# Causal sign-based attention, layer normalisation and capacity-limited expert feed-forward with routing

A Trainium2 kernel in raw Bass, and a series of changes to it. Each change is traced through the code, then its result is given.

The kernel takes four sequences of 2048 tokens of width 256 and works in groups of 512 tokens, four groups a sequence. In the attention phase SP loads `x`, PE turns the signs of the first sequence and SP's transposing DMAs those of the later ones, PE computes scores in PSUM banks 0 to 3, ACT, DVE and Pool split scores and values into high and low parts, and PE sums the products. Pool computes the signed values and the normalisation factors, and scatters the row and number of each token that has a slot into the DRAM buffer `expert_rows`. The second phase walks through 32 experts of 320 slots each: rows are loaded and turned, passed through gate, up and down products, combined, normalised, and stored by token number from `ids`. Every engine has its own program, and explicit semaphore counts order all of them.

## The inputs

The reference program's inputs, by name, type and shape:

~~~text
L0_attn_x: float32 [4, 2048, 256]
L0_attn_bv_q: float32 [256]
L0_attn_bv_k: float32 [256]
L0_attn_bv_v: float32 [256]
L0_ffn_w_router: float32 [256, 32]
L0_ffn_w_gate: float32 [32, 256, 256]
L0_ffn_w_up: float32 [32, 256, 256]
L0_ffn_w_down: float32 [32, 256, 256]
~~~

## The kernel

This version passes the check below. Parts that the changes do not touch are left out, as marked.

~~~python
from contextlib import ExitStack
import numpy as np
import concourse.bass as bass
from concourse import mybir
ALU = mybir.AluOpType
ACT = mybir.ActivationFunctionType
AX_X = mybir.AxisListType.X
F32 = mybir.dt.float32
F32R = mybir.dt.float32r
BF16 = mybir.dt.bfloat16
U32 = mybir.dt.uint32
P = 128
EPS = 1e-5
MASKED = -30000.0
SKIP = 65536.0
NOBODY = 1 << 20
GT = 4
GQ = GT * P
WRING = 5
SB = 4
PV = SB
SUM = {0: (4, 4), 1: (13, 13), 2: (23, 24), 3: (40, 40)}
STATS = {3: 1, 0: 6, 1: 17, 2: 25}
NORM = {3: (6, 6, 7, 7), 0: (10, 11, 11, 11), 1: (21, 22, 23, 23), 2: (30, 31, 31, 32)}
TURN = {3: 5, 0: 11, 1: 20, 2: 29}
COPY = {3: 9, 0: 14, 1: 23, 2: 33}
ROUTE = {3: 6, 0: 12, 1: 24, 2: 30}
LCOPY = {3: 9, 0: 16, 1: 28, 2: 34}
LTURN = {3: 6, 0: 13, 1: 26, 2: 31}
PICK = {3: 9, 0: 16, 1: 29, 2: 33}
COUNT = {3: 8, 0: 17, 1: 28, 2: 34}
EXPS = {3: 14, 0: 18, 1: 31, 2: 35}
PLACE = {3: 11, 0: 20, 1: 30, 2: 38}
GATE = {3: (14, 15), 0: (18, 19), 1: (30, 30), 2: (37, 39)}
AHEAD = (0, 1)
SIGN = {2: 0, 3: 17, 0: 25, 1: 37}
PREP = {2: 6, 3: 17, 0: 35, 1: 36}
QUERY = {2: 7, 3: 20, 0: 26, 1: 39}
KEY = {1: (1, 3), 2: (8, 10), 3: (24, 24), 0: (31, 33)}
VHIGH = {2: 13, 3: 26, 0: 34, 1: 39}
def kernel_body(nc, x, bv_q, bv_k, bv_v, w_router, w_gate, w_up, w_down, out):
    B, T, D = x.shape
    E, _, F = w_gate.shape
    NT = B * T // P
    NG = T // GQ
    DC, FC = D // P, F // P
    N_TOK = B * T
    CAP = -(-5 * N_TOK // (4 * E))
    ROW = D + 2
    CT = -(-CAP // P)
    CFULL = CAP // P
    CREST = CAP - CFULL * P
    SLOTS = E * CAP
    ZR = 2
    assert NG == 4 and DC == 2 and FC == 2 and NT == 64 and CREST > 0 and E == 32
    STEPS = [(g, j) for g in range(NG) for j in range(GT * g + GT)]
    OFF = [0, 4, 12, 24]
    NS = len(STEPS)
    END = [OFF[g] + GT * g + GT for g in range(NG)]
    U = 4
    assert (E - 4) % U == 0
    out_rows = out.rearrange("b t d -> (b t) d")
    buf = nc.dram_tensor("expert_rows", [SLOTS, ROW], F32)
    buf_rows = buf.ap()
    with ExitStack() as ctx:
        def sb(name, shape, dt):
            return ctx.enter_context(nc.sbuf_tensor(name, shape, dt))
        def sem(name):
            return ctx.enter_context(nc.semaphore(name))
        ps = ctx.enter_context(nc.psum_tensor("ps", [P, 8, 512], F32))
# ... lines 71 to 84 left out
        spare = sb("spare", [P, 1], F32)
        xall = sb("xall", [P, NT, D], F32)
        v_hl = sb("v_hl", [P, 2, T // P, D], F32R)
        sgn = sb("sgn", [P, DC, GT, P], BF16)
        q_t = sb("q_t", [P, NG, DC, GQ], BF16)
        k_t = sb("k_t", [P, DC, T], BF16)
        a_buf = sb("a_buf", [P, 2 * FC * CAP], F32)
        hl_ring = sb("hl_ring", [P, 2, WRING, GQ], F32R)
        res_even = sb("res", [P, GT, D], F32)
        stats = sb("stats", [P, 2, GT, 6], F32)
        mv = sb("mv", [P, GT, 2], F32)
        small = sb("small", [P, 8, GT], F32)
        xrow = sb("xrow", [P, 2, GT, ROW], F32)
# ... lines 98 to 110 left out
        WK = 5
        w_h, w_l = (v_hl[:, n, 0:WK * 3, :].rearrange("p (s k) f -> p s k f", s=3) for n in range(2))
        r_flat = hl_ring[:, :, :, :].rearrange("p a r t -> p (a r t)")
        XN = DC * 2 * CAP
        x_h, x_l = (r_flat[:, n * 2 * XN:(n + 1) * 2 * XN].rearrange("p (s k t) -> p s k t", s=2, t=2 * CAP)
                    for n in range(2))
        HN = FC * CAP
        act_s = a_buf[:, 0:HN].rearrange("p (k t) -> p k t", k=FC)
        act_h = a_buf[:, HN:2 * HN].rearrange("p (s t) -> p s t", s=2)
        act_r = sb("act_r", [P, 2, 2, CAP + CREST], F32R)
        xs = sb("xs", [P, U, CT, ROW], F32)
        zero = xs[:, 0, :, :].rearrange("p a w -> p (a w)")[:, 0:ZR * ROW]
        RO = CT * ROW
        res_odd = xs[:, :, :, :].rearrange("p s t w -> p (s t w)")[:, RO:RO + GT * D]\
            .rearrange("p (i d) -> p i d", d=D)
        res = (res_even, res_odd)
        z = sb("z", [P, 2, CT, D], F32)
        v_f32 = z[:, :, :, :].rearrange("p a t d -> p (a t) d")[:, 0:GT, :]
        zst = sb("zst", [P, CT, 6], F32)
        zmv = sb("zmv", [P, 2, CT, 2], F32)
        zrs = sb("zrs", [P, 2, 4, CT], F32)
        zq = sb("zq", [P, 5, CT], F32)
        ids = sb("ids", [P, U, CT], U32)
        o_s = alone[:, :, 0:CT, :]
        x_in = [sem(f"x_in{q}") for q in range(NG)]
        bvec_in = sem("bvec_in")
        bv_row_in = sem("bv_row_in")
        w_r_in = sem("w_r_in")
        zero_step = sem("zero_step")
# ... lines 140 to 151 left out
        vh_ready = sem("vh_ready")
        v_ready = sem("v_ready")
        sgn_turned = sem("sgn_turned")
        qt_ready = sem("qt_ready")
        qt_in = sem("qt_in")
        kt_ready = sem("kt_ready")
        scores_ready = sem("scores_ready")
        a_ready = sem("a_ready")
        ah_ready = sem("ah_ready")
        al_ready = sem("al_ready")
        pv_done = sem("pv_done")
        res_ready = sem("res_ready")
        stats_step = sem("stats_step")
# ... lines 165 to 206 left out
        zmv_clear = sem("zmv_clear")
        zmv_ready = sem("zmv_ready")
        zr_step = sem("zr_step")
        zrs_ready = sem("zrs_ready")
        zq_step = sem("zq_step")
        root_ready = sem("root_ready")
        ids_half = sem("ids_half")
        ids_ready = sem("ids_ready")
        os_ready = sem("os_ready")
        os_out = [sem(f"os_out{i}") for i in range(2)]
        def atleast(eng, s, value, settle=False):
            if isinstance(value, int) and value <= 0:
                return
            if settle and not isinstance(value, int):
                value = eng.to_reg(value)
                eng.wait_ge(consts, 10)
            eng.wait_ge(s, value)
        block = ctx.enter_context(nc.Block())
        M0, M1 = 6, 7
        RN = 8
        logits = ps[:, M0, 0:GT * E].rearrange("p (i e) -> p i e", e=E)
        own_pos, over = (ps[:, M0, (GT + n) * E:(GT + n) * E + GT] for n in range(2))
        def x1_by_act(G, tiles):
            return G * GT + (min(tiles, GT // 2) if isinstance(G, int) and G == B * NG - 1 else tiles)
        def tiles_of(e):
            return range(CFULL + e % 2)
        def tiles_to(e):
            return (2 * CFULL + 1) * (e // 2) + CFULL * (e % 2)
        def turned_cols(e):
            return (e % 2) * CAP, (e % 2) * CAP + CAP
        def tile_cols(e, t):
            if t == CFULL:
                return (0, CREST) if e % 2 else (CFULL * P, CAP)
            lo = t * P + (e % 2) * CREST
            return lo, lo + P
        def pair_tile_cols(e, t):
            if t == CFULL:
                return (0, P) if e % 2 else (CFULL * P, CFULL * P + P)
            lo = t * P + (e % 2) * P
            return lo, lo + P
        def own_cols(e):
            return (e % 2) * CREST, (e % 2) * CREST + CAP
        def cols(k):
# ... lines 250 to 252 left out
        def _(sp):
            def load_x(b, q):
                src = x[b, q * GQ:(q + 1) * GQ, :].rearrange("(i p) d -> p i d", p=P)
                sp.dma_start(xall[:, bass.ds(b * (T // P) + GT * q, GT), :], src).then_inc(x_in[q], 16)
            load_x(0, 0)
            sp.dma_start(bv_row[:, :], bv_v.partition_broadcast(P)).then_inc(bv_row_in, 16)
            for n, v in enumerate((bv_q, bv_k)):
                sp.dma_start(bvec[:, n, :], v.rearrange("(c p) -> p c", p=P),
                             allow_slow_non_contiguous=True).then_inc(bvec_in, 16)
            load_x(0, 1)
            sp.dma_start(w_r[:, :, :], w_router.rearrange("(c p) e -> p c e", p=P)).then_inc(w_r_in, 16)
            for q in range(2, NG):
                load_x(0, q)
            sp.wait_ge(zero_step, 3)
            zrows = buf_rows.rearrange("(n p r) w -> n p (r w)", p=P, r=ZR)
            for n in range(SLOTS // (P * ZR)):
                sp.dma_start(zrows[n], zero).then_inc(zero_out, 16)
            def store_alone(G, par):
                atleast(sp, alone_ready, G + 1)
                dst = out_rows[bass.ds(G * GQ, GQ), :].rearrange("(i p) d -> p i d", p=P)
                sp.dma_start(dst, alone[:, par, :, :]).then_inc(alone_out[par], 16)
            def turn_signs(b, q):
                sp.wait_ge(sgn_ready, b * NG + q + 1)
                sp.wait_ge(scores_ready, (b - 1) * NS + min(NS, OFF[3] + GT * q + GT))
                sp.dma_start(q_t[:, q, :, :].rearrange("p c (i t) -> p (c i) t", t=P),
                             sgn[:, :, :, :].rearrange("p c i d -> p (c i d)"), transpose=True).then_inc(qt_in, 16)
            def next_x(b, q):
                sp.wait_ge(v_ready, (b - 1) * NG + q + 1)
                sp.wait_ge(sgn_ready, (b - 1) * NG + q + 1)
                load_x(b, q)
            for b in range(1, B):
                G = (b - 1) * NG
# ... lines 285 to 301 left out
            def load_raw(e, s):
                for n, w in enumerate((w_gate, w_up, w_down)):
                    sp.dma_start(raw[:, s, 2 * n:2 * n + 2, :],
                                 w[e].rearrange("(c p) f -> p c f", p=P)).then_inc(raw_in[s], 16)
            def load_xs(e):
                rows = buf_rows[e * CAP:e * CAP + CFULL * P, :]
                sp.dma_start(xs[:, e % U, 0:CFULL, :], rows.rearrange("(i p) w -> p i w", p=P))\
                    .then_inc(xs_in[e % U], 16)
            def load_rest(m):
                for h in range(2):
                    e = 2 * m + h
                    sp.dma_start(xs[h * CREST:(h + 1) * CREST, m % U, CFULL, :],
                                 buf_rows[e * CAP + CFULL * P:(e + 1) * CAP, :]).then_inc(rest_in[m % U], 16)
            last = (B - 1) * NG
            for s in range(U):
                sp.wait_ge(res_ready, 6 * (s + 1))
                load_raw(s, s)
            for q in range(NG - 1):
                store_alone(last + q, q % 2)
            for par in range(2):
                sp.wait_ge(scattered[par], 16 * GT * B * NG // 2)
            load_xs(0)
            load_xs(1)
            store_alone(last + NG - 1, (NG - 1) % 2)
            load_xs(2)
            load_rest(1)
            load_xs(3)
            load_rest(2)
            load_rest(3)
            for e in range(E - U):
                sp.wait_ge(z_step, tiles_to(e + 1))
                sp.wait_ge(ids_ready, e + 1)
                load_xs(e + U)
                if e % 2 and e // 2 + U < E // 2:
                    load_rest(e // 2 + U)
                sp.wait_ge(wh_ready, e + 1)
                sp.wait_ge(wl_ready, e + 1)
                sp.wait_ge(y_done, (e + 1) * CT)
                load_raw(e + U, e % U)
            for par in range(2):
                sp.wait_ge(alone_out[par], 16 * B * NG // 2)
        @block.gpsimd
        def _(pool):
            g_ = nc.gpsimd
            g_.memset(zero, 0.0).then_inc(zero_step, 1)
            pool.wait_ge(zero_step, 1)
# ... lines 348 to 369 left out
            def values_signed(b, q):
                atleast(pool, x_in[q], (b + 1) * 16, settle=True)
                atleast(pool, v_ready, b * NG + q, settle=True)
                g_.tensor_tensor(v_f32, xall[:, bass.ds(b * (T // P) + GT * q, GT), :],
                                 bv_row[:, :].unsqueeze(1).broadcast_to([P, GT, D]), ALU.mult).then_inc(vs_ready, 1)
            def values_low(b, q):
                sl = slice(GT * q, GT * q + GT)
                atleast(pool, vh_ready, b * NG + q + 1, settle=True)
                g_.tensor_tensor(v_hl[:, 1, sl, :], v_f32, v_hl[:, 0, sl, :].bitcast(F32), ALU.subtract)\
                    .then_inc(v_ready, 1)
            def rstd(G, par):
                atleast(pool, mv_ready, (G + 1) * GT, settle=True)
                atleast(pool, alone_ready, G, settle=True)
                base = G * RN
                atleast(pool, x1_ready, G * GT, settle=True)
                var = mv[:, :, 1]
                g_.tensor_scalar(small[:, 0, :], var, EPS, None, ALU.add).then_inc(rstd_step, 1)
                g_.tensor_tensor(small[:, 6, :], mv[:, :, 0], mone[:, :], ALU.mult).then_inc(rstd_step, 1)
                atleast(pool, rstd_step, base + 2, settle=True)
                g_.tensor_tensor(small[:, 1, :], small[:, 0, :], mhalf[:, :], ALU.pow).then_inc(rstd_step, 1)
                atleast(pool, rstd_step, base + 3, settle=True)
                g_.tensor_tensor(small[:, 7, :], small[:, 6, :], small[:, 1, :], ALU.mult).then_inc(rstd_step, 1)
                g_.tensor_tensor(small[:, 2, :], var, small[:, 1, :], ALU.mult).then_inc(rstd_step, 1)
                atleast(pool, rstd_step, base + 5, settle=True)
                g_.tensor_tensor(small[:, 3, :], small[:, 2, :], small[:, 1, :], ALU.mult).then_inc(rstd_step, 1)
                atleast(pool, rstd_step, base + 6, settle=True)
                g_.tensor_scalar(small[:, 4, :], small[:, 3, :], EPS / 4, None, ALU.add).then_inc(rstd_step, 1)
                atleast(pool, rstd_step, base + 7, settle=True)
                g_.tensor_tensor(small[:, 5, :], small[:, 4, :], mhalf[:, :], ALU.pow).then_inc(rstd_step, 1)
            def rows_alone(G, half, par):
                atleast(pool, rstd_step, G * RN + RN, settle=True)
                atleast(pool, x1_ready, x1_by_act(G, GT), settle=True)
                atleast(pool, alone_out[par], half * 16, settle=True)
                g_.tensor_tensor(alone[:, par, :, :], xrow[:, par, :, 0:D],
                                 small[:, 5, :].unsqueeze(2).broadcast_to([P, GT, D]), ALU.mult)\
                    .then_inc(alone_ready, 1)
            def token_numbers(G, par):
                g_.tensor_copy(xrow[:, par, :, D + 1].bitcast(U32), tok[:, :]).then_inc(tok_step, 1)
                atleast(pool, tok_step, G * 2 + 1, settle=True)
                g_.tensor_scalar(tok[:, :], tok[:, :], float(GQ), None, ALU.add).then_inc(tok_step, 1)
                atleast(pool, tok_step, G * 2 + 2, settle=True)
            def scatter(G, par):
                atleast(pool, gate_ready, G + 1, settle=True)
                atleast(pool, slot_ready, G + 1, settle=True)
                for i in range(GT):
                    g_.indirect_dma_start(
                        out=buf_rows, out_offset=bass.IndirectOffsetOnAxis(ap=slot[:, par, i:i + 1], axis=0),
                        in_=xrow[:, par, i, :], in_offset=None, bounds_check=SLOTS - 1,
                        oob_is_err=False).then_inc(scattered[par], 16)
            def batch(b, first, last):
                n = b * NG
                if not first:
                    rstd(n - 1, 1)
                    rows_alone(n - 1, 2 * b - 1, 1)
                    token_numbers(n - 1, 1)
                rstd(n, 0)
                values_signed(b, 2)
                values_low(b, 2)
                rows_alone(n, 2 * b, 0)
                token_numbers(n, 0)
                if not first:
                    scatter(n - 1, 1)
                rstd(n + 1, 1)
                values_signed(b, 3)
                if first:
                    pool.wait_ge(zero_out, 16 * (SLOTS // (P * ZR)))
                rows_alone(n + 1, 2 * b, 1)
                token_numbers(n + 1, 1)
                scatter(n, 0)
                rstd(n + 2, 0)
                values_low(b, 3)
                if not last:
                    values_signed(b + 1, 0)
                rows_alone(n + 2, 2 * b + 1, 0)
                token_numbers(n + 2, 0)
                scatter(n + 1, 1)
                if not last:
                    values_low(b + 1, 0)
                    values_signed(b + 1, 1)
                if not last:
                    scatter(n + 2, 0)
                    values_low(b + 1, 1)
            pool.wait_ge(consts, 10)
            pool.wait_ge(bv_row_ready, 1)
            pool.wait_ge(x_in[0], 16)
            g_.tensor_tensor(v_f32[:, 0:1, :], xall[:, 0:1, :], bv_row[:, :].unsqueeze(1), ALU.mult)\
                .then_inc(vs_first, 1)
            g_.tensor_tensor(v_f32[:, 1:GT, :], xall[:, 1:GT, :],
                             bv_row[:, :].unsqueeze(1).broadcast_to([P, GT - 1, D]), ALU.mult).then_inc(vs_ready, 1)
            pool.wait_ge(v_first, 1)
            pool.wait_ge(v_ready, 1)
            values_signed(0, 1)
            values_low(0, 1)
            batch(0, True, False)
            for b in range(1, B - 1):
                batch(b, False, False)
            batch(B - 1, False, True)
            last = (B - 1) * NG
            def numbers(R, n):
                e, p = R * U + n, n % 2
                pool.wait_ge(xs_in[e % U], 16 * (e // U + 1))
                atleast(pool, os_out[p], 16 * (CFULL + p) * (e // 2 - 1))
                g_.tensor_copy(ids[:, e % U, 0:CFULL], xs[:, e % U, 0:CFULL, D + 1].bitcast(U32)).then_inc(ids_half, 1)
                if p == 1:
                    m = e // 2
                    pool.wait_ge(rest_in[m % U], 32 * (m // U + 1))
                    g_.tensor_copy(ids[:, e % U, CFULL:CT], xs[:, m % U, CFULL:CT, D + 1].bitcast(U32))\
                        .then_inc(ids_half, 1)
                pool.wait_ge(ids_half, 3 * (e // 2) + 1 + 2 * p)
                pool.sem_inc(ids_ready, 1)
            def second_rstd(R, n):
                e, p = R * U + n, n % 2
                ct = CFULL + p
                pool.wait_ge(zmv_ready, tiles_to(e + 1))
                g_.tensor_scalar(zrs[:, p, 0, 0:ct], zmv[:, p, 0:ct, 1], EPS / 4, None, ALU.add).then_inc(zr_step, 1)
                g_.tensor_tensor(zrs[:, p, 3, 0:ct], zmv[:, p, 0:ct, 0], mone[:, 0:ct], ALU.mult).then_inc(zr_step, 1)
                pool.wait_ge(zr_step, 3 * e + 2)
                g_.tensor_tensor(zrs[:, p, 1, 0:ct], zrs[:, p, 0, 0:ct], mhalf[:, 0:ct], ALU.pow)\
                    .then_inc(zr_step, 1)
                pool.wait_ge(zr_step, 3 * e + 3)
                g_.tensor_tensor(zrs[:, p, 2, 0:ct], zrs[:, p, 3, 0:ct], zrs[:, p, 1, 0:ct], ALU.mult)\
                    .then_inc(zrs_ready, 1)
            def store(R, n, tiles):
                e, p = R * U + n, n % 2
                pool.wait_ge(ids_ready, e + 1)
                for t in tiles:
                    pool.wait_ge(os_ready, tiles_to(e) + t + 1)
                    g_.indirect_dma_start(
                        out=out_rows, out_offset=bass.IndirectOffsetOnAxis(ap=ids[:, e % U, t:t + 1], axis=0),
                        in_=o_s[:, p, t, :], in_offset=None, bounds_check=N_TOK - 1,
                        oob_is_err=False).then_inc(os_out[p], 16)
            rstd(last + 3, 1)
            scatter(last + 2, 0)
            pool.wait_ge(x1_ready, x1_by_act(last + 3, GT))
            pool.wait_ge(x1_late, GT // 2)
            token_numbers(last + 3, 1)
            scatter(last + 3, 1)
            rows_alone(last + 3, 2 * B - 1, 1)
            def turn(R, n):
                if n >= 3:
                    store(R, n - 3, range(1))
                if n >= 2:
                    second_rstd(R, n - 2)
                numbers(R, n)
                if n >= 3:
                    store(R, n - 3, tiles_of(n - 3)[1:])
            turn(0, 0)
            turn(0, 1)
            turn(0, 2)
            for par in range(2):
# ... lines 520 to 523 left out
            RL = (E - 4) // U
# ... lines 525 to 530 left out
            for par in range(2):
                pool.wait_ge(os_out[par], 16 * (CFULL + par) * E // 2)
        @block.scalar
        def _(act):
# ... lines 535 to 585 left out
            def batch(b, first, last):
                for k in range(NS):
                    weights(b, k)
                    for g in (3, 0, 1, 2):
                        if g == 3 and first:
                            continue
                        bb = b - 1 if g == 3 else b
                        turn = 2 * b + {3: -1, 0: 0, 1: 0, 2: 1}[g]
                        for i in range(GT):
                            if k == NORM[g][i]:
                                normalise(bb * NG + g, turn, g % 2, range(i, i + 1))
                        if k == COPY[g]:
                            copy_x1t(bb * NG + g)
                        if k == LCOPY[g]:
                            copy_lgt(bb * NG + g)
                        if k == EXPS[g]:
                            gates(bb * NG + g)
                    if first and k == 0:
                        signs(0, 1)
                    if first and k == 5:
                        values_high(0, 1)
                    for q in range(NG):
                        if q in AHEAD and last:
                            continue
                        bb = b + 1 if q in AHEAD else b
                        if k == (max(SIGN[q], 4) if first else SIGN[q]):
                            signs(bb, q)
                        if k == VHIGH[q]:
                            values_high(bb, q)
                    if last and k in (NS - 4, NS - 2):
                        act.wait_ge(pv_done, (B - 1) * NS + OFF[3] + 2 * WK)
                        high_weights(0, (k - NS + 4) // 2)
# ... lines 618 to 623 left out
            act.wait_ge(qt_ready, 1)
            s_.activation(k_t[:, 0, 0:GQ], q_t[:, 0, 0, :], ACT.Copy, scale=qk_sgn[:, 0:1]).then_inc(kt_ready, 1)
            act.wait_ge(vs_first, 1)
            s_.activation(v_hl[:, 0, 0:1, :], v_f32[:, 0:1, :], ACT.Copy).then_inc(vh_first, 1)
# ... lines 628 to 633 left out
            copy_lgt(B * NG - 1)
            gates(B * NG - 1)
            act.wait_ge(table_ready, 1)
            s_.activation(spare[:, :], spare[:, :], ACT.Silu).then_inc(table_ready, 1)
            for par in range(2):
                act.wait_ge(scattered[par], 16 * GT * B * NG // 2)
            for e in range(2):
                act.dma_start(xs[e * CREST:(e + 1) * CREST, 0, CFULL, :],
                              buf_rows[e * CAP + CFULL * P:(e + 1) * CAP, :]).then_inc(rest_in[0], 16)
            def high_x(R, n):
                e, p = R * U + n, n % 2
                act.wait_ge(xs_turned, e + 1)
                lo, hi = turned_cols(e)
                atleast(act, gu_done, FC * (e - 2))
                atleast(act, xl_ready, e - 2)
# ... lines 649 to 654 left out
            def silu(R, n, f):
                e = R * U + n
                act.wait_ge(gu_done, FC * e + f + 1)
                atleast(act, hp_ready if f == 0 else h_ready, e)
                s_.activation(act_s[:, f, :], ps[:, 2 + 2 * f, 0:CAP], ACT.Silu).then_inc(silu_ready, 1)
            def high_hidden(R, n):
                e, p = R * U + n, n % 2
                lo, hi = own_cols(e)
                act.wait_ge(hp_ready, e + 1)
                atleast(act, y_done, (e - 1) * CT)
                s_.activation(act_r[:, p, 0, lo:hi], ps[:, 3, 0:CAP], ACT.Copy).then_inc(hh_ready, 1)
            def second_norm(R, n):
                e, p = R * U + n, n % 2
# ... lines 668 to 672 left out
            def turn(R, n, ahead=True):
                if ahead and n >= 1:
                    high_weights(R, n + 1)
                silu(R, n, 0)
                if ahead:
                    high_x(R, n + 1)
                high_hidden(R, n)
                if n >= 2:
                    second_norm(R, n - 2)
                silu(R, n, 1)
# ... lines 683 to 690 left out
            RL = (E - 4) // U
# ... lines 692 to 700 left out
        def _(pe):
            mm = nc.tensor.matmul
            def keep_warm(n, bank=0, moving=q_t[:, 0, 0, :]):
                for _ in range(n):
                    mm(ps[:, bank, 0:moving.shape[-1]], onesb[:, :], moving, start=True, stop=True)
            def scores(b, k):
                g, j, lo = cols(k)
                n = b * NS + k
                if j == 0:
                    if b == 0:
                        pe.wait_ge(qt_ready, g + 1)
                    else:
                        pe.wait_ge(qt_in, 16 * ((b - 1) * NG + g + 1))
                if j == GT * g:
                    pe.wait_ge(kt_ready, DC * (b * NG + g + 1))
                atleast(pe, al_ready, n - SB + 1)
                o = ps[:, k % SB, lo:GQ]
                diag = j >= GT * g
                for c in range(DC):
                    last = mm(o, k_t[:, c, j * P:(j + 1) * P], q_t[:, g, c, lo:GQ],
                              start=(c == 0), stop=(c == DC - 1 and not diag))
# ... lines 722 to 724 left out
            def values(b, k):
# ... lines 726 to 743 left out
                last.then_inc(pv_done, 1)
            def turn_signs(b, q):
                n = b * NG + q
                pe.wait_ge(sgn_ready, n + 1)
                o = ps[:, M1, :].bitcast(BF16).rearrange("p (c t) -> p c t", c=DC)
                for c in range(DC):
                    for i in range(GT):
                        last = nc.tensor.transpose(o[:, c, i * P:(i + 1) * P], sgn[:, c, i, :],
                                                   identb[:, :])
                last.then_inc(sgn_turned, 1)
# ... lines 754 to 772 left out
            def turn_logits(G):
                pe.wait_ge(lgt_ready, G + 1)
                nc.tensor.transpose(ps[:, M0, 0:GT * E], lg_t[:, :], ident[:, :]).then_inc(logits_done, 1)
# ... lines 776 to 786 left out
            def batch(b, first, last):
                for k in range(NS):
                    if first and k < 2:
                        values(0, k)
                        if k == 0:
                            turn_signs(0, 1)
                        else:
                            scores(0, SB)
                            scores(0, SB + 1)
                    else:
                        if k + SB < NS:
                            scores(b, k + SB)
                        elif not last:
                            scores(b + 1, k + SB - NS)
                        values(b, k)
                    for g in (3, 0, 1, 2):
                        if g == 3 and first:
                            continue
                        G = (b - 1 if g == 3 else b) * NG + g
                        if k == TURN[g]:
                            prepared = NG if b > 0 else 2 + sum(PREP[q] < k for q in (2, 3))
                            atleast(pe, slot_ready, G)
                            pe.wait_ge(qt_ready, prepared)
                            turn_x1(G, g % 2)
                        if k == ROUTE[g]:
                            router(G)
                        if k == LTURN[g]:
                            turn_logits(G)
                        if k == COUNT[g]:
                            counts(G)
                    for q in range(NG):
                        if first and k == PREP[q] and q not in AHEAD:
                            pe.wait_ge(qt_ready, q)
                            turn_signs(0, q)
            pe.wait_ge(consts, 10)
            keep_warm(28, moving=identb[:, :])
            turn_signs(0, 0)
            keep_warm(12, moving=identb[:, :])
            for k in range(SB):
                scores(0, k)
            keep_warm(5, bank=M0)
            batch(0, True, False)
            for b in range(1, B - 1):
                batch(b, False, False)
            batch(B - 1, False, True)
            G = B * NG - 1
            pe.wait_ge(al_ready, B * NS)
            keep_warm(22)
            pe.wait_ge(slot_ready, G)
            for c in range(DC):
                for i in (2, 0, 3, 1):
                    if i < GT // 2:
                        pe.wait_ge(x1_ready, x1_by_act(G, i + 1))
                    else:
                        pe.wait_ge(x1_late, i + 1 - GT // 2)
                    turned = nc.tensor.transpose(ps[:, M0 + c, i * P:(i + 1) * P],
                                                 xrow[:, 1, i, c * P:(c + 1) * P], ident[:, :])
                turned.then_inc(x1_turned, 1)
            router(G)
            turn_logits(G)
            keep_warm(6)
            counts(G)
            keep_warm(49)
            def turn_x(R, n):
                e = R * U + n
                m = e // 2
                pe.wait_ge(xs_in[e % U], 16 * (e // U + 1))
                atleast(pe, xh_ready, e)
                atleast(pe, xl_ready, e)
                for c in range(DC):
                    for t in range(CFULL):
                        last = nc.tensor.transpose(ps[:, c, t * P:(t + 1) * P], xs[:, e % U, t, c * P:(c + 1) * P],
                                                   ident[:, :])
                if e % 2 == 0:
                    pe.wait_ge(rest_in[m % U], 32 * (m // U + 1))
                    for c in range(DC):
                        last = nc.tensor.transpose(ps[:, c, CFULL * P:CT * P], xs[:, m % U, CFULL, c * P:(c + 1) * P],
                                                   ident[:, :])
                last.then_inc(xs_turned, 1)
# ... lines 866 to 888 left out
            def down(R, n):
                e, s, p = R * U + n, n % U, n % 2
                pe.wait_ge(hl_ready, e + 1)
                pe.wait_ge(h_ready, e + 1)
                pe.wait_ge(raw_in[s], 48 * (R + n // U + 1))
                atleast(pe, z_step, tiles_to(e))
                wh, wl = w_h[:, e % 3, 4, :], w_l[:, e % 3, 4, :]
                for t in range(CT):
                    bank, side = 6 + t // 2, slice((t % 2) * D, (t % 2 + 1) * D)
                    lo, hi = pair_tile_cols(e, t)
                    o = ps[:, bank, side]
                    mm(o, act_r[:, p, 0, lo:hi], wh, start=(t < CFULL or p == 0), stop=False, skip_group_check=True)
                    mm(o, act_r[:, p, 0, lo:hi], wl, start=False, stop=False, skip_group_check=True)
                    mm(o, act_r[:, p, 1, lo:hi], wh, start=False, stop=False, skip_group_check=True)
                    lo, hi = tile_cols(e, t)
                    row = CREST if t == CFULL and p == 1 else 0
                    last = mm(ps[row:row + hi - lo, bank, side], act_h[:, p, lo:hi], raw[:, s, 5, :], start=False,
                              stop=True, skip_group_check=True)
                    last.then_inc(y_done, 1)
            def turn(R, n, ahead=True):
                gate_up(R, n, 0)
                if ahead:
                    turn_x(R, n + 1)
                if n >= 1:
                    down(R, n - 1)
                gate_up(R, n, 1)
            pe.wait_ge(below_ready, B * NG)
            pe.wait_ge(slot_ready, B * NG)
            pe.wait_ge(zmv_clear, 1)
            pe.wait_ge(pad_ready, 2)
            turn_x(0, 0)
            keep_warm(4, bank=M0)
            turn(0, 0)
            turn(0, 1)
            for R in range((E - 4) // U):
                for n in range(2, 2 + U):
                    turn(R, n)
            RL = (E - 4) // U
# ... lines 927 to 930 left out
        def _(dve):
            v_ = nc.vector
            dve.wait_ge(bsgn_ready, 1)
            v_.tensor_tensor(qk_sgn[:, :], bsgn[:, 0, :], bsgn[:, 1, :], ALU.mult).then_inc(qksgn_ready, 1)
            v_.memset(hot[:, 0, GT, :], 0.0).then_inc(seen_ready, 1)
            v_.memset(act_r[:, 0, :, CAP:CAP + CREST].bitcast(F32), 0.0).then_inc(pad_ready, 1)
            v_.memset(act_r[:, 1, :, 0:CREST].bitcast(F32), 0.0).then_inc(pad_ready, 1)
            dve.wait_ge(qksgn_ready, 1)
            dve.wait_ge(consts, 10)
            def queries(b, q):
                n = b * NG + q
                dve.wait_ge(sgn_turned, n + 1)
                o = ps[:, M1, :].bitcast(BF16).rearrange("p (c t) -> p c t", c=DC)
                v_.tensor_copy(q_t[:, q, :, :], o).then_inc(qt_ready, 1)
            def keys(b, q, c):
                if b == 0:
                    dve.wait_ge(qt_ready, q + 1)
                else:
                    dve.wait_ge(qt_in, 16 * ((b - 1) * NG + q + 1))
                v_.tensor_scalar(k_t[:, c, q * GQ:(q + 1) * GQ], q_t[:, q, c, :], qk_sgn[:, c:c + 1], None, ALU.mult)\
                    .then_inc(kt_ready, 1)
            def low(b, k):
                g, j, lo = cols(k)
# ... lines 954 to 958 left out
                v_.tensor_tensor(hl_ring[:, 1, r, lo:GQ], ps[:, k % SB, lo:GQ],
                                 hl_ring[:, 0, r, lo:GQ].bitcast(F32), ALU.subtract).then_inc(al_ready, 1)
            def residual(G, i, done, par):
                dve.wait_ge(pv_done, done)
                atleast(dve, x1_ready, (G - 1) * GT)
                v_.tensor_tensor(res[par][:, i:i + 2, :], ps[:, PV + i // 2, :].rearrange("p (i d) -> p i d", d=D),
                                 xall[:, bass.ds(G * GT + i, 2), :], ALU.add).then_inc(res_ready, 2)
            def row_statistics(G, i, par):
                dve.wait_ge(res_ready, G * GT + i + 2)
# ... lines 968 to 975 left out
            SN = 7
# ... lines 977 to 1056 left out
            def batch(b, first, last):
                for k in range(NS):
                    low(b, k)
                    if first and k == 0:
                        dve.wait_ge(vh_ready, 1)
                        v_.tensor_tensor(v_hl[:, 1, 1:GT, :], v_f32[:, 1:GT, :], v_hl[:, 0, 1:GT, :].bitcast(F32),
                                         ALU.subtract).then_inc(v_ready, 1)
                    if first and k == 2:
                        queries(0, 1)
                    for g in range(NG):
                        for i in (0, 2):
                            if k == SUM[g][i // 2]:
                                add_pair(b, g, i)
                            if k + NS == SUM[g][i // 2] and not first:
                                add_pair(b - 1, g, i)
                    for g in (3, 0, 1, 2):
                        if g == 3 and first:
                            continue
                        G = (b - 1 if g == 3 else b) * NG + g
                        if k == STATS[g]:
                            statistics(G, g % 2)
                        if k in (PICK[g], PICK[g] + 1):
                            pick(G, k - PICK[g])
                        if k == PLACE[g]:
                            place(G, g % 2)
                        for part in range(2):
                            if k == GATE[g][part]:
                                gate(G, g % 2, part)
                    for q in range(NG):
                        if first and k == QUERY[q] and q not in AHEAD:
                            queries(0, q)
                        for c in range(DC):
                            if k == (max(KEY[q][c], 3) if first else KEY[q][c]) and not (q == 0 and last):
                                keys(b + 1 if q == 0 else b, q, c)
            queries(0, 0)
            dve.wait_ge(qt_ready, 1)
            v_.tensor_scalar(k_t[:, 1, 0:GQ], q_t[:, 0, 1, :], qk_sgn[:, 1:2], None, ALU.mult).then_inc(kt_ready, 1)
            dve.wait_ge(vh_first, 1)
            v_.tensor_tensor(v_hl[:, 1, 0:1, :], v_f32[:, 0:1, :], v_hl[:, 0, 0:1, :].bitcast(F32), ALU.subtract)\
                .then_inc(v_first, 1)
            dve.wait_ge(vs_ready, 1)
            v_.tensor_copy(v_hl[:, 0, 1:GT, :], v_f32[:, 1:GT, :]).then_inc(vh_ready, 1)
            batch(0, True, False)
# ... lines 1100 to 1102 left out
            G = B * NG - 1
# ... lines 1104 to 1108 left out
            for i in range(GT // 2, GT):
                v_.tensor_scalar(xrow[:, 1, i, 0:D], res[1][:, i, :], mv[:, i, 0:1], small[:, 1, i:i + 1],
                                 ALU.subtract, ALU.mult).then_inc(x1_late, 1)
            dve.wait_ge(x1_turned, G + 2)
            dve.wait_ge(logits_done, G)
            v_.tensor_copy(x1_t[:, 1, :], ps[:, M0 + 1, :]).then_inc(x1t_late, 1)
            pick(G, 0)
            pick(G, 1)
# ... lines 1117 to 1130 left out
            def hidden(R, n, f):
                e, p = R * U + n, n % 2
                dve.wait_ge(silu_ready, FC * e + f + 1)
                up = ps[:, 3 + 2 * f, 0:CAP]
                if f == 0:
                    v_.tensor_tensor(up, act_s[:, f, :], up, ALU.mult).then_inc(hp_ready, 1)
                else:
                    atleast(dve, y_done, (e - 1) * CT)
                    v_.tensor_tensor(act_h[:, p, :], act_s[:, f, :], up, ALU.mult).then_inc(h_ready, 1)
            def low_hidden(R, n):
                e, p = R * U + n, n % 2
                lo, hi = own_cols(e)
                dve.wait_ge(hh_ready, e + 1)
                v_.tensor_tensor(act_r[:, p, 1, lo:hi], ps[:, 3, 0:CAP], act_r[:, p, 0, lo:hi].bitcast(F32),
                                 ALU.subtract).then_inc(hl_ready, 1)
# ... lines 1146 to 1148 left out
            def combine(R, n):
                e, p = R * U + n, n % 2
                m = e // 2
                atleast(dve, os_ready, tiles_to(e - 1) if e > 0 else 0)
                dve.wait_ge(xs_in[e % U], 16 * (e // U + 1))
                if p == 1:
                    dve.wait_ge(rest_in[m % U], 32 * (m // U + 1))
                for t in tiles_of(e):
                    rows = xs[:, m % U if t == CFULL else e % U, t, :]
                    dve.wait_ge(y_done, e * CT + min(CT, t // 2 * 2 + 2))
                    v_.scalar_tensor_tensor(out=z[:, p, t, :], in0=ps[:, 6 + t // 2, (t % 2) * D:(t % 2 + 1) * D],
                                            scalar=rows[:, D:D + 1], in1=rows[:, 0:D],
                                            op0=ALU.mult, op1=ALU.add).then_inc(z_step, 1)
                    if t > 0:
                        z_statistics(e, t - 1, p)
# ... lines 1164 to 1168 left out
            def turn(R, n, ahead=True):
                hidden(R, n, 0)
                if ahead:
                    low_x(R, n + 1)
                if ahead and n >= 1:
                    low_weights(R, n + 1)
                low_hidden(R, n)
                if n >= 1:
                    combine(R, n - 1)
                hidden(R, n, 1)
# ... lines 1179 to 1184 left out
            RL = (E - 4) // U
# ... lines 1186 to 1203 left out
_INS = ["L0_attn_x", "L0_attn_bv_q", "L0_attn_bv_k", "L0_attn_bv_v", "L0_ffn_w_router", "L0_ffn_w_gate",
        "L0_ffn_w_up", "L0_ffn_w_down"]
_OUTS = [((4, 2048, 256), "float32")]
def kernel(**inputs):
# ... lines 1208 to 1213 left out
    for name in _INS:
        a = _np.ascontiguousarray(inputs[name])
        arrays[f"in_{name}_dram"] = a
        args.append(nc.dram_tensor(f"in_{name}_dram", a.shape, _mybir.dt.from_np(a.dtype), kind="ExternalInput").ap())
    for i, (shape, dtype) in enumerate(_OUTS):
        dt = _mybir.dt.from_np(_np.dtype(dtype))
        args.append(nc.dram_tensor(f"out_{i}_dram", shape, dt, kind="ExternalOutput").ap())
# ... lines 1221 to 1225 left out
~~~

## The check

Each version is built for the chip and then run in the instruction-level simulator with its race detector on. The run must end, and the outputs must be finite and agree with the reference within bounds. A version can fail by a data race (a PSUM bank conflict among them), a semaphore race, a deadlock, NaN or inf, wrong values, a read of memory that it has not written, or a refusal by the build. The simulator fills memory that was never written with NaN and refuses most reads of bytes that still belong to an earlier tile.

## Change 1, to the kernel above

~~~diff
--- before.py
+++ after.py
@@ -155,6 +155,7 @@
         qt_ready = sem("qt_ready")
         qt_in = sem("qt_in")
         kt_ready = sem("kt_ready")
+        key_first = sem("key_first")
         scores_ready = sem("scores_ready")
         a_ready = sem("a_ready")
         ah_ready = sem("ah_ready")
@@ -454,6 +455,7 @@
             pool.wait_ge(x_in[0], 16)
             g_.tensor_tensor(v_f32[:, 0:1, :], xall[:, 0:1, :], bv_row[:, :].unsqueeze(1), ALU.mult)\
                 .then_inc(vs_first, 1)
+            pool.wait_ge(kt_ready, 1)
             g_.tensor_tensor(v_f32[:, 1:GT, :], xall[:, 1:GT, :],
                              bv_row[:, :].unsqueeze(1).broadcast_to([P, GT - 1, D]), ALU.mult).then_inc(vs_ready, 1)
             pool.wait_ge(v_first, 1)
@@ -712,7 +714,9 @@
                     else:
                         pe.wait_ge(qt_in, 16 * ((b - 1) * NG + g + 1))
                 if j == GT * g:
-                    pe.wait_ge(kt_ready, DC * (b * NG + g + 1))
+                    if n == 0:
+                        pe.wait_ge(key_first, 1)
+                    pe.wait_ge(kt_ready, DC * (b * NG + g + 1) - 1)
                 atleast(pe, al_ready, n - SB + 1)
                 o = ps[:, k % SB, lo:GQ]
                 diag = j >= GT * g
@@ -1090,7 +1094,7 @@
                                 keys(b + 1 if q == 0 else b, q, c)
             queries(0, 0)
             dve.wait_ge(qt_ready, 1)
-            v_.tensor_scalar(k_t[:, 1, 0:GQ], q_t[:, 0, 1, :], qk_sgn[:, 1:2], None, ALU.mult).then_inc(kt_ready, 1)
+            v_.tensor_scalar(k_t[:, 1, 0:GQ], q_t[:, 0, 1, :], qk_sgn[:, 1:2], None, ALU.mult).then_inc(key_first, 1)
             dve.wait_ge(vh_first, 1)
             v_.tensor_tensor(v_hl[:, 1, 0:1, :], v_f32[:, 0:1, :], v_hl[:, 0, 0:1, :].bitcast(F32), ALU.subtract)\
                 .then_inc(v_first, 1)
~~~

The first write of `k_t`'s second half now signals a new semaphore `key_first`, `scores` waits on it and on `kt_ready` lowered by one, and Pool waits for `kt_ready` before its second `v_f32` product. Two things are to be checked: whether every `kt_ready` threshold still implies the `k_t` writes it guards, and whether `kt_ready` reaches 1 independently of `vs_ready` and by one definite increment.

With the first `k_t[:, 1, 0:GQ]` write moved to `key_first`, `kt_ready` gets one increment from ACT's `k_t[:, 0, 0:GQ]` write and one from each `keys` call. Block (b, g) is complete after 1 + 2(4b + g) increments, which equals `DC * (b * NG + g + 1) - 1`: 1 for (0, 0), 3 for (0, 1), 9 for (1, 0). The `KEY` table issues the calls on DVE in that block order. The moved write is covered by `pe.wait_ge(key_first, 1)` at `n == 0`, and every later score matmul stands behind that wait on PE. Each threshold implies its writes.

ACT's write waits for `qt_ready` 1, which comes from `queries(0, 0)`, which waits for `turn_signs(0, 0)`. ACT's `act.wait_ge(vs_first, 1)` stands behind the write, and Pool raises `vs_first` before its new wait. DVE's first `keys` call stands behind `dve.wait_ge(vs_ready, 1)`, and Pool raises `vs_ready` only after `pool.wait_ge(kt_ready, 1)`. The step from 0 to 1 is therefore ACT's alone, and no circle closes.

Verdict: it passes the check.

Result: the version passed the check.

## Change 2, on top of change 1

~~~diff
--- before.py
+++ after.py
@@ -455,7 +455,7 @@
             pool.wait_ge(x_in[0], 16)
             g_.tensor_tensor(v_f32[:, 0:1, :], xall[:, 0:1, :], bv_row[:, :].unsqueeze(1), ALU.mult)\
                 .then_inc(vs_first, 1)
-            pool.wait_ge(kt_ready, 1)
+            pool.wait_ge(key_first, 1)
             g_.tensor_tensor(v_f32[:, 1:GT, :], xall[:, 1:GT, :],
                              bv_row[:, :].unsqueeze(1).broadcast_to([P, GT - 1, D]), ALU.mult).then_inc(vs_ready, 1)
             pool.wait_ge(v_first, 1)
@@ -828,17 +828,18 @@
             keep_warm(12, moving=identb[:, :])
             for k in range(SB):
                 scores(0, k)
-            keep_warm(5, bank=M0)
+            turn_signs(0, 1)
+            keep_warm(6, bank=M0)
             batch(0, True, False)
             for b in range(1, B - 1):
                 batch(b, False, False)
             batch(B - 1, False, True)
             G = B * NG - 1
             pe.wait_ge(al_ready, B * NS)
-            keep_warm(22)
+            keep_warm(15)
             pe.wait_ge(slot_ready, G)
             for c in range(DC):
-                for i in (2, 0, 3, 1):
+                for i in (0, 2, 1, 3):
                     if i < GT // 2:
                         pe.wait_ge(x1_ready, x1_by_act(G, i + 1))
                     else:
@@ -850,7 +851,7 @@
             turn_logits(G)
             keep_warm(6)
             counts(G)
-            keep_warm(49)
+            keep_warm(44)
             def turn_x(R, n):
                 e = R * U + n
                 m = e // 2
~~~

Pool's opening wait moves to `key_first`, PE issues `turn_signs(0, 1)` ahead of `batch(0, True, False)`, the last group's transposes are reordered, and `keep_warm` counts change. Two things are to be checked: whether `sgn_turned` and bank `M1` advance exactly once per sign block that `queries` reads, and whether each reordered transpose waits for its own `xrow` tile through `x1_ready` or `x1_late`.

`turn_signs(0, 1)` now stands ahead of `batch(0, True, False)`, and `batch` still calls it at `k == 0` when `first`. Each call writes eight transposes into bank `M1` = 7 and adds 1 to `sgn_turned`. After `turn_signs(0, 0)` the count is 1, the new call makes it 2, and the repeat makes it 3.

At `k == 2` DVE runs `queries(0, 1)`, whose wait is `sgn_turned` 2. The new call meets it. The repeat waits only for `sgn_ready` 2, already reached, so nothing holds it until DVE has read bank 7, and nothing holds DVE until the repeat ends. PE's write and DVE's read share the bank on all 128 partitions, unordered. The Trainium skill's page "PSUM — Partial Sum Buffer" calls this a collision that can corrupt the read, even though the repeat rewrites the same values.

The count also runs one ahead, so `queries(0, 2)` no longer waits for its own block; DVE meets that only at `k == 7`. In the reordered loop, tiles 0 and 1 still wait for `x1_ready` 61 and 62, and tiles 2 and 3 for `x1_late` 1 and 2.

Verdict: it fails with a data race.

Result: the version failed with a data race.

~~~text
PsumBankConflict: PSUM bank conflict (core 0): DVE READ(ps) and the earlier PE WRITE(ps) both use PSUM bank 7, partitions 0-31, and nothing orders them: the earlier instruction is PE instruction #90 and engine DVE is only synchronized with PE instructions through #68. Two engines may not access one 2048-byte PSUM bank within the same 32-partition quadrant at the same time, reads included and whether or not their bytes overlap (here partitions 0-127 on PE and 0-127 on DVE): the bank is one single-ported RAM per partition and the hardware does not arbitrate. On trn2 the NEFF runs to completion and NRT reports TRAINIUM_NC_ERROR_TYPE_PSUM_COLLISION (NRT_EXEC_COMPLETED_WITH_ERR, code 1004), a colliding read can return corrupted data and a colliding Activation or DVE write is mostly dropped; measured for every pairing of a PE write, an Activation read or write and a DVE read or write in one block, clean across quadrants and across banks. Order the two with a semaphore wait, or put them on different banks. (neuron-cc's scheduler fences such pairs, in a pass concourse does not run; Tile serializes the accesses to each PSUM bank.)
[cut]
~~~

## Change 3, on top of change 1

This one passes the check and is taken as given; later changes start from it.

~~~diff
--- before.py
+++ after.py
@@ -88,7 +88,7 @@
         sgn = sb("sgn", [P, DC, GT, P], BF16)
         q_t = sb("q_t", [P, NG, DC, GQ], BF16)
         k_t = sb("k_t", [P, DC, T], BF16)
-        a_buf = sb("a_buf", [P, 2 * FC * CAP], F32)
+        a_buf = sb("a_buf", [P, FC * CAP], F32)
         hl_ring = sb("hl_ring", [P, 2, WRING, GQ], F32R)
         res_even = sb("res", [P, GT, D], F32)
         stats = sb("stats", [P, 2, GT, 6], F32)
@@ -116,7 +116,7 @@
                     for n in range(2))
         HN = FC * CAP
         act_s = a_buf[:, 0:HN].rearrange("p (k t) -> p k t", k=FC)
-        act_h = a_buf[:, HN:2 * HN].rearrange("p (s t) -> p s t", s=2)
+        act_h = sb("act_h", [P, 2, CAP + CREST], F32)
         act_r = sb("act_r", [P, 2, 2, CAP + CREST], F32R)
         xs = sb("xs", [P, U, CT, ROW], F32)
         zero = xs[:, 0, :, :].rearrange("p a w -> p (a w)")[:, 0:ZR * ROW]
@@ -235,11 +235,6 @@
             return (2 * CFULL + 1) * (e // 2) + CFULL * (e % 2)
         def turned_cols(e):
             return (e % 2) * CAP, (e % 2) * CAP + CAP
-        def tile_cols(e, t):
-            if t == CFULL:
-                return (0, CREST) if e % 2 else (CFULL * P, CAP)
-            lo = t * P + (e % 2) * CREST
-            return lo, lo + P
         def pair_tile_cols(e, t):
             if t == CFULL:
                 return (0, P) if e % 2 else (CFULL * P, CFULL * P + P)
@@ -322,6 +317,7 @@
             for par in range(2):
                 sp.wait_ge(scattered[par], 16 * GT * B * NG // 2)
             load_xs(0)
+            sp.dma_start(xs[CREST:2 * CREST, 0, CFULL, :], buf_rows[CAP + CFULL * P:2 * CAP, :]).then_inc(rest_in[0], 16)
             load_xs(1)
             store_alone(last + NG - 1, (NG - 1) % 2)
             load_xs(2)
@@ -421,6 +417,7 @@
                 n = b * NG
                 if not first:
                     rstd(n - 1, 1)
+                    values_low(b, 1)
                     rows_alone(n - 1, 2 * b - 1, 1)
                     token_numbers(n - 1, 1)
                 rstd(n, 0)
@@ -446,16 +443,16 @@
                 scatter(n + 1, 1)
                 if not last:
                     values_low(b + 1, 0)
+                    pool.wait_ge(gate_step, 3 * (n + 2) + 2)
                     values_signed(b + 1, 1)
                 if not last:
                     scatter(n + 2, 0)
-                    values_low(b + 1, 1)
             pool.wait_ge(consts, 10)
             pool.wait_ge(bv_row_ready, 1)
             pool.wait_ge(x_in[0], 16)
             g_.tensor_tensor(v_f32[:, 0:1, :], xall[:, 0:1, :], bv_row[:, :].unsqueeze(1), ALU.mult)\
                 .then_inc(vs_first, 1)
-            pool.wait_ge(kt_ready, 1)
+            pool.wait_ge(key_first, 1)
             g_.tensor_tensor(v_f32[:, 1:GT, :], xall[:, 1:GT, :],
                              bv_row[:, :].unsqueeze(1).broadcast_to([P, GT - 1, D]), ALU.mult).then_inc(vs_ready, 1)
             pool.wait_ge(v_first, 1)
@@ -639,9 +636,7 @@
             s_.activation(spare[:, :], spare[:, :], ACT.Silu).then_inc(table_ready, 1)
             for par in range(2):
                 act.wait_ge(scattered[par], 16 * GT * B * NG // 2)
-            for e in range(2):
-                act.dma_start(xs[e * CREST:(e + 1) * CREST, 0, CFULL, :],
-                              buf_rows[e * CAP + CFULL * P:(e + 1) * CAP, :]).then_inc(rest_in[0], 16)
+            act.dma_start(xs[0:CREST, 0, CFULL, :], buf_rows[CFULL * P:CAP, :]).then_inc(rest_in[0], 16)
             def high_x(R, n):
                 e, p = R * U + n, n % 2
                 act.wait_ge(xs_turned, e + 1)
@@ -904,10 +899,7 @@
                     mm(o, act_r[:, p, 0, lo:hi], wh, start=(t < CFULL or p == 0), stop=False, skip_group_check=True)
                     mm(o, act_r[:, p, 0, lo:hi], wl, start=False, stop=False, skip_group_check=True)
                     mm(o, act_r[:, p, 1, lo:hi], wh, start=False, stop=False, skip_group_check=True)
-                    lo, hi = tile_cols(e, t)
-                    row = CREST if t == CFULL and p == 1 else 0
-                    last = mm(ps[row:row + hi - lo, bank, side], act_h[:, p, lo:hi], raw[:, s, 5, :], start=False,
-                              stop=True, skip_group_check=True)
+                    last = mm(o, act_h[:, p, lo:hi], raw[:, s, 5, :], start=False, stop=True, skip_group_check=True)
                     last.then_inc(y_done, 1)
             def turn(R, n, ahead=True):
                 gate_up(R, n, 0)
@@ -919,7 +911,7 @@
             pe.wait_ge(below_ready, B * NG)
             pe.wait_ge(slot_ready, B * NG)
             pe.wait_ge(zmv_clear, 1)
-            pe.wait_ge(pad_ready, 2)
+            pe.wait_ge(pad_ready, 4)
             turn_x(0, 0)
             keep_warm(4, bank=M0)
             turn(0, 0)
@@ -939,6 +931,8 @@
             v_.memset(hot[:, 0, GT, :], 0.0).then_inc(seen_ready, 1)
             v_.memset(act_r[:, 0, :, CAP:CAP + CREST].bitcast(F32), 0.0).then_inc(pad_ready, 1)
             v_.memset(act_r[:, 1, :, 0:CREST].bitcast(F32), 0.0).then_inc(pad_ready, 1)
+            v_.memset(act_h[:, 0, CAP:CAP + CREST], 0.0).then_inc(pad_ready, 1)
+            v_.memset(act_h[:, 1, 0:CREST], 0.0).then_inc(pad_ready, 1)
             dve.wait_ge(qksgn_ready, 1)
             dve.wait_ge(consts, 10)
             def queries(b, q):
@@ -1140,7 +1134,8 @@
                     v_.tensor_tensor(up, act_s[:, f, :], up, ALU.mult).then_inc(hp_ready, 1)
                 else:
                     atleast(dve, y_done, (e - 1) * CT)
-                    v_.tensor_tensor(act_h[:, p, :], act_s[:, f, :], up, ALU.mult).then_inc(h_ready, 1)
+                    lo, hi = own_cols(e)
+                    v_.tensor_tensor(act_h[:, p, lo:hi], act_s[:, f, :], up, ALU.mult).then_inc(h_ready, 1)
             def low_hidden(R, n):
                 e, p = R * U + n, n % 2
                 lo, hi = own_cols(e)
~~~

## Change 4, on top of change 3

~~~diff
--- before.py
+++ after.py
@@ -130,7 +130,8 @@
         zmv = sb("zmv", [P, 2, CT, 2], F32)
         zrs = sb("zrs", [P, 2, 4, CT], F32)
         zq = sb("zq", [P, 5, CT], F32)
-        ids = sb("ids", [P, U, CT], U32)
+        NIDS = 2 * U
+        ids = sb("ids", [P, NIDS, CT], U32)
         o_s = alone[:, :, 0:CT, :]
         x_in = [sem(f"x_in{q}") for q in range(NG)]
         bvec_in = sem("bvec_in")
@@ -211,8 +212,7 @@
         zrs_ready = sem("zrs_ready")
         zq_step = sem("zq_step")
         root_ready = sem("root_ready")
-        ids_half = sem("ids_half")
-        ids_ready = sem("ids_ready")
+        ids_in = [sem(f"ids_in{i}") for i in range(NIDS)]
         os_ready = sem("os_ready")
         os_out = [sem(f"os_out{i}") for i in range(2)]
         def atleast(eng, s, value, settle=False):
@@ -303,6 +303,16 @@
                 rows = buf_rows[e * CAP:e * CAP + CFULL * P, :]
                 sp.dma_start(xs[:, e % U, 0:CFULL, :], rows.rearrange("(i p) w -> p i w", p=P))\
                     .then_inc(xs_in[e % U], 16)
+            def load_ids(e):
+                o = e % NIDS
+                sp.dma_start(ids[:, o, 0:CFULL],
+                             buf_rows[e * CAP:e * CAP + CFULL * P, D + 1:D + 2].bitcast(U32)
+                             .rearrange("(i p) w -> p (i w)", p=P), allow_slow_non_contiguous=True).then_inc(ids_in[o], 16)
+                if e % 2:
+                    for h in range(2):
+                        rows = buf_rows[(e - 1 + h) * CAP + CFULL * P:(e + h) * CAP, D + 1:D + 2].bitcast(U32)
+                        sp.dma_start(ids[h * CREST:(h + 1) * CREST, o, CFULL:CT], rows,
+                                     allow_slow_non_contiguous=True).then_inc(ids_in[o], 16)
             def load_rest(m):
                 for h in range(2):
                     e = 2 * m + h
@@ -325,9 +335,10 @@
             load_xs(3)
             load_rest(2)
             load_rest(3)
+            for e in range(U):
+                load_ids(e)
             for e in range(E - U):
                 sp.wait_ge(z_step, tiles_to(e + 1))
-                sp.wait_ge(ids_ready, e + 1)
                 load_xs(e + U)
                 if e % 2 and e // 2 + U < E // 2:
                     load_rest(e // 2 + U)
@@ -335,6 +346,8 @@
                 sp.wait_ge(wl_ready, e + 1)
                 sp.wait_ge(y_done, (e + 1) * CT)
                 load_raw(e + U, e % U)
+                atleast(sp, os_out[e % 2], 16 * (CFULL + e % 2) * (e // 2 - 1))
+                load_ids(e + U)
             for par in range(2):
                 sp.wait_ge(alone_out[par], 16 * B * NG // 2)
         @block.gpsimd
@@ -464,18 +477,6 @@
                 batch(b, False, False)
             batch(B - 1, False, True)
             last = (B - 1) * NG
-            def numbers(R, n):
-                e, p = R * U + n, n % 2
-                pool.wait_ge(xs_in[e % U], 16 * (e // U + 1))
-                atleast(pool, os_out[p], 16 * (CFULL + p) * (e // 2 - 1))
-                g_.tensor_copy(ids[:, e % U, 0:CFULL], xs[:, e % U, 0:CFULL, D + 1].bitcast(U32)).then_inc(ids_half, 1)
-                if p == 1:
-                    m = e // 2
-                    pool.wait_ge(rest_in[m % U], 32 * (m // U + 1))
-                    g_.tensor_copy(ids[:, e % U, CFULL:CT], xs[:, m % U, CFULL:CT, D + 1].bitcast(U32))\
-                        .then_inc(ids_half, 1)
-                pool.wait_ge(ids_half, 3 * (e // 2) + 1 + 2 * p)
-                pool.sem_inc(ids_ready, 1)
             def second_rstd(R, n):
                 e, p = R * U + n, n % 2
                 ct = CFULL + p
@@ -490,7 +491,7 @@
                     .then_inc(zrs_ready, 1)
             def store(R, n, tiles):
                 e, p = R * U + n, n % 2
-                pool.wait_ge(ids_ready, e + 1)
+                pool.wait_ge(ids_in[e % NIDS], 16 * (1 + 2 * p) * (e // NIDS + 1))
                 for t in tiles:
                     pool.wait_ge(os_ready, tiles_to(e) + t + 1)
                     g_.indirect_dma_start(
@@ -509,7 +510,6 @@
                     store(R, n - 3, range(1))
                 if n >= 2:
                     second_rstd(R, n - 2)
-                numbers(R, n)
                 if n >= 3:
                     store(R, n - 3, tiles_of(n - 3)[1:])
             turn(0, 0)
~~~

Pool's `numbers` copies are replaced by SP DMAs that load token numbers from `buf_rows` into a doubled `ids`, with `store` waiting on per-slot `ids_in` semaphores. Two things are to be checked: whether the `ids` slot that `store` indexes for expert `e` is the one `load_ids(e)` fills and `ids_in` guards, and whether the `os_out` wait protects each slot until its earlier readers finish.

`load_ids(e)` fills `ids[:, o, ...]` and counts on `ids_in[o]` with `o = e % NIDS`, modulo 8. `store` waits on `ids_in[e % NIDS]` but still indexes `ids[:, e % U, t:t + 1]`, modulo 4. For experts 0 to 3 the two agree. Expert 4's numbers go to slot 4; its `store` waits for `ids_in[4]` 16 and then reads slot 0, whose loads count on `ids_in[0]`. Pool's only earlier waits there were expert 0's, for 16.

Slot 0 is loaded again by `load_ids(8)`, at SP's loop index 4, which raises `ids_in[0]` to 32. Its guard is `os_out[0]` at 16 * 2 * 1 = 32, the two tiles of expert 0. Expert 4's tiles are not in that count, and SP's other waits concern DVE, PE and ACT work, not Pool's stores. The DMA's write of slot 0 and expert 4's read of it are unordered: a data race.

There is a second fault: in either order slot 0 holds expert 0's or 8's numbers, so expert 4's rows go to wrong tokens. The race detector acts during the run, before outputs are compared.

Verdict: it fails with a data race.

Result: the version failed with a data race.

~~~text
RaceCondition: Single-core race (core 0)
READ(ids) without proper synchronization with prior op WRITE(ids) that updates ids_in0 to 32, but this READ only waited on ids_in0 >= 16. The prior op is SDMA packets on HWDGE queue of SP (qSPDynamicHW) engines 0,1,2,3,4,5,6,7,8,9,10,11,12,13,14,15 (#151 on engine 0).
Prior Instruction I-295 :  SP DMACopy wait:S[os_out0]>=32 out=[dt.uint32@ids_set:[[24, 128], [1, 2], [1, 1]]] in=[dt.uint32@expert_rows_set+660737:[[258, 128], [33024, 2], [1, 1]]] queue=qSPDynamicHW mode=Copy oob_is_err=True cce_op=AluOpType.bypass single_packet=False ant_dge_precooked=True  update:S[ids_in0]+=16
[cut]
~~~
